# A change to a kernel

A Trainium2 kernel in raw Bass. Each change is traced through the code before it is run; then its result is given, and at the end why.

## The inputs

From the reference program:

~~~python
kernel_name = 'mk_perceiver_d1_seqx_r8_4dff60'
~~~

The reference program's inputs, by name, type and shape:

~~~text
x: float32 [64, 64, 128]
ctx_1024: float32 [64, 128, 128]
L0_xattn_Wq: float32 [128, 128]
L0_xattn_bq: float32 [128]
L0_xattn_Wk: float32 [128, 128]
L0_xattn_bk: float32 [128]
L0_xattn_Wv: float32 [128, 128]
L0_xattn_bv: float32 [128]
L0_xattn_Wo: float32 [128, 128]
L0_xattn_bo: float32 [128]
L0_xattn_gamma: float32 [128]
L0_xattn_beta: float32 [128]
L0_attn_Wq: float32 [128, 128]
L0_attn_bq: float32 [128]
L0_attn_Wk: float32 [128, 128]
L0_attn_bk: float32 [128]
L0_attn_Wv: float32 [128, 128]
L0_attn_bv: float32 [128]
L0_attn_Wo: float32 [128, 128]
L0_attn_bo: float32 [128]
L0_ffn_shared_w1: float32 [512, 128]
L0_ffn_shared_w2: float32 [128, 512]
L0_ffn_experts_w1: float32 [8, 512, 128]
L0_ffn_experts_w2: float32 [8, 128, 512]
L0_ffn_gate_w: float32 [8, 128]
~~~

## The kernel

This version passes the check below. Parts that the changes do not touch are left out, as marked.

~~~python
import numpy as np
import concourse.bass as bass
from concourse import mybir
from contextlib import ExitStack
F32 = mybir.dt.float32
F16 = mybir.dt.float16
BF16 = mybir.dt.bfloat16
U32 = mybir.dt.uint32
I32 = mybir.dt.int32
ALU = mybir.AluOpType
ACT = mybir.ActivationFunctionType
AX = mybir.AxisListType
B, S, SK, D = 64, 64, 128, 128
HEADS = 16
HD = D // HEADS
P = 128
EPS = 1e-5
E, HID = 8, 512
XSCALE = float(HD) ** -0.5
ASCALE = float(D) ** -0.5
MASKED = -1e30
CONSTS = 57
NT = B * S // P
HALVES = 16
PAIRS = 2
CB = 4
GROUPS = 4
JH = 4
UNITS = PAIRS * GROUPS
VW = 2 * HD + 1
NE = E + 1
CH = HID // P
# ... lines 33 to 40 stand in the diff
BU = CH // 2
T = B * S
REGION = T + BR
ROW = D + 2
BLOCKS = -(-((2 * T + E * (BR - 1)) // BR) // 8) * 8
LB = 8
N0 = BEFORE * CH
N1 = N0 + BLOCKS * BU
NU = N1 + (FG - BEFORE) * CH
NOWHERE = 1 << 20
ROWS = ["xbq", "xbk", "xbv", "xbo", "abq", "abk", "abv", "abo", "gamma", "beta"]
MATS = ["xWq", "xWk", "xWv", "xWo", "aWq", "aWk", "aWv", "aWo"]
# ... lines 53 to 61 left out
GATE_STEPS = 9
# ... lines 63 to 69 left out
WSCALE = 256.0
# ... lines 71 to 75 left out
def need(eng, sem, value):
    if not isinstance(value, int) or value > 0:
        eng.wait_ge(sem, value)
def perceiver(nc, x, ctx, mats, rows, sw1, sw2, ew1, ew2, gate_w, out):
    es = ExitStack()
    with es:
        def sb(name, shape, dt=F32):
            return es.enter_context(nc.sbuf_tensor(name, shape, dt))
        def sem(name):
            return es.enter_context(nc.semaphore(name))
        attention = ExitStack()
        def asb(name, shape, dt=F32):
            return attention.enter_context(nc.sbuf_tensor(name, shape, dt))
        x_all = sb("x_all", [P, NT, D])
        x2T_hi = sb("x2T_hi", [P, NT * P], F16)
        x2T_lo = sb("x2T_lo", [P, NT * P], F16)
        rows_of = sb("rows_of", [P, NT, 2, ROW])
        ident = sb("ident", [P, P])
        neg_ident = sb("neg_ident", [P, P], BF16)
        ones_row = sb("ones_row", [1, P])
        head_sel = sb("head_sel", [P, GROUPS, JH])
        head_mask = sb("head_mask", [P, JH])
        causal = sb("causal", [P, P])
        minus_half = sb("minus_half", [P, 2])
# ... lines 100 to 106 stand in the diff
        gateT = vec[:, len(ROWS):len(ROWS) + E]
        gate_hi = sb("gate_hi", [P, E], F16)
        gate_lo = sb("gate_lo", [P, E], F16)
        iota8 = sb("iota8", [P, E])
        before = sb("before", [P, P], F16)
        ones16 = sb("ones16", [P, P], F16)
        region = sb("region", [P, E])
        block_no = sb("block_no", [1, BLOCKS + 1])
        block_no_i = sb("block_no_i", [1, BLOCKS + 1], I32)
        fills = sb("fills", [1, T // BR])
        fills_i = sb("fills_i", [1, T // BR], I32)
        upto = sb("upto", [1, E, E])
        padding = sb("padding", [P, BT, ROW])
        wait_mark = sb("wait_mark", [P, 1])
        w_in = sb("w_in", [P, 4, CH, P])
        W1_hi = sb("W1_hi", [P, NE * HID], F16)
        W1_lo = sb("W1_lo", [P, NE * HID], F16)
        W2_hi = sb("W2_hi", [P, NE * HID], F16)
        W2_lo = sb("W2_lo", [P, NE * HID], F16)
        lg = sb("lg", [P, NT, E])
        top = sb("top", [P, NT, 8])
        idx = sb("idx", [P, NT, 8], U32)
        idxf = sb("idxf", [P, NT, 2])
        g12 = sb("g12", [P, NT, 2])
        gtmp = sb("gtmp", [P, NT])
        chosen = [sb(f"chosen{n}", [P, NT, E], F16) for n in range(2)]
# ... lines 133 to 138 left out
        load = sb("load", [1, E])
        fill = sb("fill", [1, E, T // BR])
# ... lines 141 to 156 left out
        mat_in = asb("mat_in", [P, len(MATS), D])
        WT = asb("WT", [P, len(MATS), D])
# ... lines 159 to 169 left out
        V_hi = [asb(f"V_hi{r}", [P, CB * HEADS // 2, VW], F16) for r in range(2)]
        V_lo = [asb(f"V_lo{r}", [P, CB * HEADS // 2, VW], F16) for r in range(2)]
# ... lines 172 to 198 left out
        h32 = [sb(f"h32_{r}", [P, U_N]) for r in range(RING)]
        h_hi = [sb(f"h_hi{r}", [P, U_N], F16) for r in range(RING)]
        h_lo = [sb(f"h_lo{r}", [P, U_N], F16) for r in range(RING)]
        xrow = [sb(f"xrow{r}", [P, BT, ROW]) for r in range(LB)]
# ... lines 203 to 209 stand in the diff
        T_ps = bank[0:2]
        M_ps = bank[2:4]
        PV_ps = bank[4:6]
        X_ps = bank[6:8]
        XB = {n: X_ps[b] for n, _, _, b in MISC}
        W_ps = bank[2:6]
        G_ps = X_ps[0]
# ... lines 217 to 223 stand in the diff
        setup_pe, setup_ev, setup_dve = sem("setup_pe"), sem("setup_ev"), sem("setup_dve")
        mm = {n: sem(f"mm_{n}") for n in SLOT_OF}
        ev = {n: sem(f"ev_{n}") for n in SLOT_OF}
        m_done, max_done = sem("m_done"), sem("max_done")
        t_done, exp_done = sem("t_done"), sem("exp_done")
        v_done, norm_done, norm_step = sem("v_done"), sem("norm_done"), sem("norm_step")
        p_hi_done, p_lo_dve, p_lo_pool = sem("p_hi_done"), sem("p_lo_dve"), sem("p_lo_pool")
        q_ready, k_hi_ready, v_hi_ready = sem("q_ready"), sem("k_hi_ready"), sem("v_hi_ready")
        qm_hi_ready, qlo_full, qm_lo_ready = sem("qm_hi_ready"), sem("qlo_full"), sem("qm_lo_ready")
        LN = ["x", "y", "x1", "x2"]
        stat = {n: sem(f"stat_{n}") for n in LN}
        vpe_done = {n: sem(f"vpe_{n}") for n in LN}
        rstd_done = {n: sem(f"rstd_{n}") for n in LN}
        normed = {n: sem(f"normed_{n}") for n in LN}
        xb_done, yg_done, x1_done, x1b_done = sem("xb_done"), sem("yg_done"), sem("x1_done"), sem("x1b_done")
        x2_done = ev["z"]
        sm_max, nbias_done, p2_done, rrs_done = sem("sm_max"), sem("nbias_done"), sem("p2_done"), sem("rrs_done")
        x2T_hi_done = sem("x2T_hi_done")
        wt_pe, wt_hi, wt_lo = sem("wt_pe"), sem("wt_hi"), sem("wt_lo")
        lg_ev, gate_step, gate_exp = sem("lg_ev"), sem("gate_step"), sem("gate_exp")
        u_done, silu_done, hhi_done, hlo_done = sem("u_done"), sem("silu_done"), sem("hhi_done"), sem("hlo_done")
        d_done, y_done = sem("d_done"), sem("y_done")
        picked, placed, padded = sem("picked"), sem("placed"), sem("padded")
        table, tables_ready = sem("table"), sem("tables_ready")
        row_step, rows_full, block_seen = sem("row_step"), sem("rows_full"), sem("block_seen")
        listed_done = sem("listed_done")
# ... lines 250 to 256 stand in the diff
        x_v = x.rearrange("(t two) s d -> (two s) t d", two=2)
        out_v = out.rearrange("(t two) s d -> (two s) t d", two=2)
        ctx_v = ctx.rearrange("b k d -> k b d")
        def two_tiles(h):
            return slice(2 * h, 2 * h + 2) if isinstance(h, int) else bass.ds(h * 2, 2)
        def one_tile(h, t):
# ... lines 263 to 270 stand in the diff
                step(i * 2 + 1, 1)
            for h in range(HALVES - 2, HALVES + 2):
                step(h, h % 2)
        def beside(h, s):
            return s if isinstance(h, int) and h == PART_STEP else None
        def weights_at(h, s):
            n = h * UNITS + s - WEIGHTS_FROM if isinstance(h, int) else -1
# ... lines 278 to 288 left out
        def low_part(eng, h, s):
            eng.wait_ge(p_hi_done, UNITS * h + s + 1)
            need(eng, v_done, UNITS * h + s - 3)
            eng.tensor_tensor(p_lo[:, s % 4, :], p32[:, s % 2, :], p_hi[:, s % 4, :],
                              ALU.subtract).then_inc(low_of(h, s)[0], 1)
        def bank_free(eng, name, h):
            at = [n for n, *_ in MISC].index(name)
            own = MISC[at][3]
            for back in list(range(at - 1, -1, -1)) + list(range(len(MISC) - 1, at, -1)):
                n, _, rel, b = MISC[back]
                hh = h + rel - (1 if back > at else 0)
                if b == own and runs(n, hh):
                    eng.wait_ge(ev[n], 1 if n in ONCE else (hh + 1) * (2 if n == "z" else 1))
                    return
        def one(n):
# ... lines 304 to 321 stand in the diff
                load(i * 2 + 1, 1)
            for n in range(2 * NE):
                e = n // 2
                w = ((ew1, ew2)[n % 2][e] if e < E else (sw1, sw2)[n % 2])
                need(sp, wt_pe, n - 3)
                sp.dma_start(w_in[:, n % 4, :, :],
                             w.rearrange("(c p) d -> p c d", p=P) if n % 2 == 0 else w.rearrange("d (c h) -> d c h", h=P)
                             ).then_inc(w_loaded[n % 4], 16)
            sp.wait_ge(consts_pool, CONSTS)
            sp.dma_start(listed[E * REGION:E * REGION + BR, :].rearrange("(a p) d -> p a d", p=P),
                         padding[:, :, :]).then_inc(padded, 16)
            sp.wait_ge(tables_ready, 3)
            for e in range(E):
                first = sp.value_load(pad0[0:1, e:e + 1], min_val=0, max_val=E * REGION - BR)
                sp.dma_start(listed[bass.ds(first, BR), :].rearrange("(a p) d -> p a d", p=P),
                             padding[:, :, :]).then_inc(padded, 16)
            sp.wait_ge(padded, 16 * (E + 1))
            sp.wait_ge(listed_done, 16 * 2 * NT)
            def fetch(i):
                for b in range(LB):
                    need(sp, scattered[b % RING], i * (32 * LB // RING) + 32 * (b // RING - 1))
                    first = sp.value_load(row0[0:1, one(i * LB + b)], min_val=0, max_val=E * REGION)
                    sp.dma_start(xrow[b][:, :, :], listed[bass.ds(first, BR), :].rearrange("(a p) d -> p a d", p=P)
                                 ).then_inc(loaded[b], 16)
            fetch(0)
            with sp.Fori(1, BLOCKS // LB) as i:
                fetch(i)
            for r in range(RING):
# ... lines 350 to 359 stand in the diff
                if g >= BEFORE:
                    sp.wait_ge(y_done, BEFORE + BLOCKS + g - BEFORE + 1)
                sp.dma_start(out_v[:, tiles, :], x_all[:, tiles, :]).then_inc(stored, 16)
            sp.wait_ge(stored, 16 * FG)
        @block.gpsimd
        def _(pool):
            pool.dma_start(gate_in[:, :], gate_w).then_inc(gate_loaded, 16)
            pool.memset(ident[:, :], 0.0).then_inc(consts_pool, 1)
            pool.memset(head_sel[:, :, :], 1.0).then_inc(consts_pool, 1)
            pool.memset(causal[:, :], 0.0).then_inc(consts_pool, 1)
            pool.wait_ge(consts_pool, 3)
            pool.affine_select(out=ident[:, :], in_=ident[:, :], compare_op=ALU.not_equal, fill=1.0, base=0,
                               pattern=[[-1, P]], channel_multiplier=1).then_inc(consts_pool, 1)
            pool.affine_select(out=head_sel[:, :, :], in_=head_sel[:, :, :], compare_op=ALU.is_ge, fill=0.0, base=0,
                               pattern=[[-JH * HD, GROUPS], [-HD, JH]], channel_multiplier=1).then_inc(consts_pool, 1)
            pool.affine_select(out=causal[:, :], in_=causal[:, :], compare_op=ALU.is_ge, fill=MASKED, base=0,
                               pattern=[[-1, P]], channel_multiplier=1).then_inc(consts_pool, 1)
            pool.wait_ge(consts_pool, 6)
            pool.affine_select(out=head_sel[:, :, :], in_=head_sel[:, :, :], compare_op=ALU.is_ge, fill=0.0,
                               base=HD - 1, pattern=[[JH * HD, GROUPS], [HD, JH]],
                               channel_multiplier=-1).then_inc(consts_pool, 1)
            pool.wait_ge(consts_pool, 7)
            pool.memset(causal[S:P, 0:S], MASKED).then_inc(consts_pool, 1)
            pool.wait_ge(consts_pool, 8)
            pool.memset(minus_half[:, :], -0.5).then_inc(consts_pool, 1)
            pool.memset(ones_row[:, :], 1.0).then_inc(consts_pool, 1)
            pool.memset(eps2[:, :], EPS).then_inc(consts_pool, 1)
            for r in range(2):
                pool.memset(V_hi[r][:, :, 2 * HD:VW], 1.0).then_inc(consts_pool, 1)
                pool.memset(V_lo[r][:, :, 2 * HD:VW], 0.0).then_inc(consts_pool, 1)
            for e in range(E):
                pool.memset(iota8[:, e:e + 1], float(e)).then_inc(consts_pool, 1)
                pool.memset(region[:, e:e + 1], float(e * REGION)).then_inc(consts_pool, 1)
                pool.memset(upto[:, e, 0:e + 1], 1.0).then_inc(consts_pool, 1)
                if e < E - 1:
                    pool.memset(upto[:, e, e + 1:E], 0.0).then_inc(consts_pool, 1)
            pool.memset(ones16[:, :], 1.0).then_inc(consts_pool, 1)
            pool.memset(padding[:, :, :], 0.0).then_inc(consts_pool, 1)
            pool.memset(before[:, :], 1.0).then_inc(consts_pool, 1)
            pool.iota(block_no_i[:, :], pattern=[[1, BLOCKS + 1]], base=0, channel_multiplier=0).then_inc(consts_pool, 1)
            pool.iota(fills_i[:, :], pattern=[[BR, T // BR]], base=0, channel_multiplier=0).then_inc(consts_pool, 1)
            for n in range(2):
                pool.iota(rows_of[:, :, n, D:D + 1].bitcast(I32), pattern=[[P, NT], [0, 1]], base=n * T,
                          channel_multiplier=1).then_inc(consts_pool, 1)
            pool.wait_ge(consts_pool, CONSTS - 4)
            pool.affine_select(out=before[:, :], in_=before[:, :], compare_op=ALU.is_gt, fill=0.0, base=0,
                               pattern=[[1, P]], channel_multiplier=-1).then_inc(consts_pool, 1)
            pool.memset(padding[:, :, D:D + 1].bitcast(I32), NOWHERE).then_inc(consts_pool, 1)
            pool.tensor_copy(block_no[:, :], block_no_i[:, :]).then_inc(consts_pool, 1)
            pool.tensor_copy(fills[:, :], fills_i[:, :]).then_inc(consts_pool, 1)
            def root(n, h):
                i = LN.index(n)
                pool.wait_ge(stat[n], h * 4 + 4)
                need(pool, normed[n], h * 2)
                pool.tensor_tensor(vpe[:, i, :], mv[:, i, :, 1], eps2[:, :], ALU.add).then_inc(vpe_done[n], 1)
                pool.wait_ge(vpe_done[n], h + 1)
                pool.tensor_tensor(rstd[:, i, :], vpe[:, i, :], minus_half[:, :], ALU.pow).then_inc(rstd_done[n], 1)
            def send(part, m):
# ... lines 418 to 423 left out
                pool.indirect_dma_start(out=listed[:, :], out_offset=bass.IndirectOffsetOnAxis(ap=row_no[:, n, t:t + 1], axis=0),
                                        in_=rows_of[:, t, n, :], in_offset=None).then_inc(listed_done, 16)
            sent = [0]
            def step(h, r):
                for s in range(UNITS):
# ... lines 429 to 447 left out
                    if s == 4 and valid(h - 1):
# ... lines 449 to 456 left out
                        pool.tensor_tensor(x1[1 - r][:, :, :], yg[:, :, :], xb[:, :, :], ALU.add).then_inc(x1_done, 1)
                    if s == 5 and valid(h - 1):
                        root("x1", h - 1)
                        pool.wait_ge(x1_done, h)
                        pool.tensor_tensor(x1b[1 - r][:, :, :], x1[1 - r][:, :, :],
                                           bcast[:, 1:2, :].broadcast_to([P, 2, D]), ALU.add).then_inc(x1b_done, 1)
                    if s == 0 and valid(h - 3):
                        root("x2", h - 3)
                    if s == 7 and valid(h):
                        pool.wait_ge(x_in, (h + 1) * 16)
# ... lines 467 to 474 stand in the diff
            for m in range(2 * (PARTS[1][1] - PARTS[1][0])):
                send(1, m)
            def scatter(i):
                for b in range(LB):
                    pool.wait_ge(y_done, i * LB + BEFORE + b + 1)
                    need(pool, block_seen, i * LB + b)
                    pool.tensor_tensor(wait_mark[:, :], eps2[:, 0:1], eps2[:, 0:1], ALU.add).then_inc(block_seen, 1)
                    for t in range(BT):
                        pool.indirect_dma_start(out=results[:, :],
                                                out_offset=bass.IndirectOffsetOnAxis(ap=xrow[b][:, t, D:D + 1].bitcast(U32), axis=0),
                                                in_=y_sb[b % RING][:, t, :], in_offset=None,
                                                bounds_check=2 * T - 1, oob_is_err=False).then_inc(scattered[b % RING], 16)
            scatter(0)
# ... lines 488 to 510 stand in the diff
            def weights_hi(n):
                act.wait_ge(wt_pe, n + 1)
                dst = (W1_hi, W2_hi)[n % 2]
                act.activation(dst[:, n // 2 * HID:n // 2 * HID + HID], W_ps[n % 4][:, :], ACT.Copy, scale=WSCALE).then_inc(wt_hi, 1)
            def second_weight(part):
                tiles = slice(*PARTS[part])
                act.wait_ge(gate_step, GATE_STEPS * part + 1)
                act.activation(gtmp[:, tiles], g12[:, tiles, 0], ACT.Exp).then_inc(gate_exp, 1)
# ... lines 519 to 521 left out
            def step(h, r):
# ... lines 523 to 597 left out
            def unit(n, k):
                act.wait_ge(u_done, n + 1)
                need(act, hlo_done, n - RING + 1)
                act.activation(h32[k % RING][:, :], U_ps[k % RING][:, :], ACT.Silu, scale=1.0 / WSCALE).then_inc(silu_done, 1)
                act.wait_ge(silu_done, n + 1)
                need(act, d_done, n - RING + 1)
                act.activation(h_hi[k % RING][:, :], h32[k % RING][:, :], ACT.Copy).then_inc(hhi_done, 1)
            def block_in(j, b):
                act.wait_ge(xT_pe, j + 1)
                if not isinstance(j, int) or j > 1:
                    act.wait_ge(u_done, j * BU + (N0 - 2 * BU + BU))
                act.activation(xT_hi[b % 2][:, :], X_ps[b % 2][:, 0:BR], ACT.Copy).then_inc(xT_hi_done, 1)
            def routed(i, end):
                for b in range(LB):
                    for q in range(BU):
# ... lines 613 to 619 stand in the diff
            second_weight(1)
            for n in range(EARLY * CH, N0):
                if n == N0 - BU:
                    block_in(0, 0)
                unit(n, n)
            routed(0, False)
            with act.Fori(1, BLOCKS // LB - 1) as i:
                routed(i, False)
            routed(BLOCKS // LB - 1, True)
            for n in range(N1, NU):
# ... lines 630 to 647 stand in the diff
                dve.memset(scratch[:, 2 * i:2 * i + 1], 0.0)
                for t in range(2):
                    dve.bn_stats(st[:, i, t, :], src[:, t, :]).then_inc(stat[n], 1)
# ... lines 651 to 654 left out
            def normalise(n, h, src, dst):
# ... lines 656 to 658 left out
                for t in range(2):
                    dve.tensor_scalar(dst[:, t, :], src[:, t, :], mv[:, i, t, 0:1], rstd[:, i, t:t + 1],
                                      ALU.subtract, ALU.mult).then_inc(normed[n], 1)
# ... lines 662 to 666 left out
            def route(part, stage):
# ... lines 668 to 670 left out
                base = GATE_STEPS * part
# ... lines 672 to 734 left out
            def step(h, r):
# ... lines 736 to 833 left out
            def block_in(j, b):
                dve.wait_ge(xT_hi_done, j + 1)
                dve.tensor_tensor(xT_lo[b % 2][:, :], X_ps[b % 2][:, 0:BR], xT_hi[b % 2][:, :],
                                  ALU.subtract).then_inc(xT_lo_done, 1)
            def block_out(i, b):
                dve.wait_ge(d_done, i * (LB * BU) + N0 + b * BU + BU)
                need(dve, scattered[b % RING], i * (32 * LB // RING) + 32 * (b // RING))
                for t in range(BT):
                    last = dve.tensor_scalar(y_sb[b % RING][:, t, :], Y_ps[b % 2][:, t * D:t * D + D],
                                             xrow[b][:, t, D + 1:D + 2], None, ALU.mult)
                last.then_inc(y_done, 1)
            def shared_out(g):
                dve.wait_ge(d_done, (g + 1) * CH if g < BEFORE else N1 + (g - BEFORE + 1) * CH)
                tiles = x_all[:, g * GT:g * GT + GT, :]
# ... lines 848 to 858 stand in the diff
                tiles = x_all[:, g * GT:g * GT + GT, :]
                dve.tensor_tensor(tiles, tiles, buf[:, 0, :, :], ALU.add).then_inc(routed_added, 1)
            def routed(i, first, end):
                for b in range(LB):
                    for q in range(BU):
# ... lines 864 to 870 stand in the diff
                                block_out(i if b else i - 1, (b - 1) % LB)
            def shared_before(first, end):
                for n in range(first, end):
# ... lines 874 to 882 stand in the diff
                route(1, stage)
            dve.wait_ge(table, 1)
            dve.tensor_tensor(fill[:, :, :], load[:, :].unsqueeze(2).broadcast_to([1, E, T // BR]),
                              fills[:, :].unsqueeze(1).broadcast_to([1, E, T // BR]), ALU.is_gt).then_inc(table, 1)
            dve.tensor_tensor(pad0[:, :], load[:, :], region[0:1, :], ALU.add).then_inc(tables_ready, 1)
            dve.wait_ge(table, 2)
            dve.tensor_reduce(nblocks[:, :], fill[:, :, :], AX.X, ALU.add).then_inc(table, 1)
            dve.wait_ge(table, 3)
            dve.tensor_tensor(t88[:, :, :], nblocks[:, :].unsqueeze(1).broadcast_to([1, E, E]), upto[:, :, :],
                              ALU.mult).then_inc(table, 1)
            dve.wait_ge(table, 4)
            dve.tensor_reduce(last_block[:, :], t88[:, :, :], AX.X, ALU.add).then_inc(table, 1)
# ... lines 895 to 899 left out
            dve.tensor_tensor(t408[:, :, :], passed[:, :, :], nblocks[:, :].unsqueeze(1).broadcast_to([1, BLOCKS + 1, E]),
                              ALU.mult).then_inc(table, 1)
            dve.wait_ge(table, 8)
            dve.tensor_reduce(b_first[:, :], t408[:, :, :], AX.X, ALU.add).then_inc(table, 1)
            dve.tensor_scalar(w_col[:, :], b_exp[:, :], float(HID), None, ALU.mult).then_inc(tables_ready, 1)
            dve.wait_ge(table, 9)
            dve.tensor_tensor(b_row[:, :], block_no[:, :], b_first[:, :], ALU.subtract).then_inc(table, 1)
            dve.wait_ge(table, 10)
            dve.tensor_scalar(b_first[:, :], b_exp[:, :], float(REGION), None, ALU.mult).then_inc(table, 1)
            dve.wait_ge(table, 11)
            dve.scalar_tensor_tensor(b_row[:, :], b_row[:, :], float(BR), b_first[:, :], ALU.mult, ALU.add).then_inc(table, 1)
            dve.wait_ge(table, 12)
            dve.tensor_scalar(row0[:, :], b_row[:, :], float(E * REGION), None, ALU.min).then_inc(tables_ready, 1)
            shared_before(EARLY * CH, N0)
            routed(0, True, False)
# ... lines 915 to 927 stand in the diff
            shared_out(FG - 1)
# ... lines 929 to 956 stand in the diff
                x = XB[name]
                if name == "xnT":
                    pe.wait_ge(normed["x"], 2 * h + 2)
                    for t in range(2):
                        last = pe.transpose(x[:, t * P:t * P + P], xn[:, t, :], ident[:, :])
                if name == "ctxT":
                    pe.wait_ge(ctx_loaded, 16 * h + 16)
                    for b in range(CB):
# ... lines 965 to 1049 left out
            def step(h, r):
# ... lines 1051 to 1138 left out
            def shared_up(n):
                g, c = (n // CH) if n < N0 else BEFORE + (n - N1) // CH, n % CH
                tokens = slice(g * GT * P, (g + 1) * GT * P)
                up(n, n, lambda _: slice(E * HID + c * P, E * HID + c * P + P), (x2T_hi[:, tokens], x2T_lo[:, tokens]), U_N)
# ... lines 1143 to 1147 left out
            def block_rows(j, b, i):
                need(pe, xT_lo_done, j - 1)
                pe.wait_ge(loaded[b % LB], (i + b // LB) * 16 + 16)
                for t in range(BT):
                    last = pe.transpose(X_ps[b % 2][:, t * P:t * P + P], xrow[b % LB][:, t, 0:D], ident[:, :])
                last.then_inc(xT_pe, 1)
            def weights_of(j):
                return pe.value_load(w_col[0:1, one(j)], min_val=0, max_val=E * HID)
            def routed_up(i, b, q, col):
                j = i * LB + b
                if q == 0:
                    pe.wait_ge(xT_hi_done, j + 1)
                    pe.wait_ge(xT_lo_done, j + 1)
                up(i * (LB * BU) + N0 + b * BU + q, b * BU + q, lambda c: bass.ds(col + (q * BU + c) * P, P),
                   (xT_hi[b % 2][:, :], xT_lo[b % 2][:, :]), BR)
            def routed_down(i, b, q, col):
                if q == 0:
                    pe.wait_ge(y_done, i * LB + BEFORE + b - 1)
# ... lines 1166 to 1204 stand in the diff
            for name in ("x2T", "x1T", "z"):
                pe.wait_ge(ev[name], HALVES)
# ... lines 1207 to 1219 stand in the diff
          "aWq": "L0_attn_Wq", "aWk": "L0_attn_Wk", "aWv": "L0_attn_Wv", "aWo": "L0_attn_Wo",
          "xbq": "L0_xattn_bq", "xbk": "L0_xattn_bk", "xbv": "L0_xattn_bv", "xbo": "L0_xattn_bo",
          "abq": "L0_attn_bq", "abk": "L0_attn_bk", "abv": "L0_attn_bv", "abo": "L0_attn_bo",
          "gamma": "L0_xattn_gamma", "beta": "L0_xattn_beta"}
# ... lines 1224 to 1238 left out
~~~

## The check

Each version is built for the chip and then run in the instruction-level simulator with its race detector on. The run must end, and the outputs must be finite and agree with the reference within bounds. A version can fail by a data race, a semaphore race, a deadlock, NaN or inf, wrong values, a read of memory that it has not written, or a refusal by the build. The simulator fills memory that was never written with NaN and refuses most reads of bytes that still belong to an earlier tile.

## Change 1, to the kernel above

~~~diff
--- before.py
+++ after.py
@@ -33,8 +33,9 @@
 RING = 4
 GT = 4
 FG = NT // GT
+AHEAD = 3
 EARLY = 3
-BEFORE = 4
+BEFORE = 6
 BT = 2
 BR = BT * P
 U_N = GT * P
@@ -100,7 +101,6 @@
         eps2 = sb("eps2", [P, 2])
         scratch = sb("scratch", [P, 8])
         row_in = sb("row_in", [len(ROWS), D])
-        row1 = sb("row1", [1, 4, D])
         vec = sb("vec", [P, len(ROWS) + E])
         bcast = sb("bcast", [P, 4, D])
         gate_in = sb("gate_in", [E, D])
@@ -203,7 +203,7 @@
         xT_hi = [sb(f"xT_hi{r}", [P, BR], F16) for r in range(2)]
         xT_lo = [sb(f"xT_lo{r}", [P, BR], F16) for r in range(2)]
         y_sb = [sb(f"y_sb{r}", [P, BT, D]) for r in range(RING)]
-        yt = [sb(f"yt{r}", [P, 2, GT, D]) for r in range(2)]
+        yt = [sb(f"yt{g}", [P, 2, GT, D]) for g in range(FG)]
         listed = nc.dram_tensor("listed", (E * REGION + BR, ROW), F32).ap()
         results = nc.dram_tensor("results", (2 * T, D), F32).ap()
         bank = [es.enter_context(nc.psum_tensor(f"bank{n}", [P, 512], F32)) for n in range(8)]
@@ -217,7 +217,8 @@
         U_ps = bank[0:4]
         Y_ps = bank[4:6]
         R_ps = X_ps[0]
-        mats_in, rows_in, x_in, ctx_loaded = sem("mats_in"), sem("rows_in"), sem("x_in"), sem("ctx_loaded")
+        x_mats_in, a_mats_in = sem("x_mats_in"), sem("a_mats_in")
+        rows_in, x_in, ctx_loaded = sem("rows_in"), sem("x_in"), sem("ctx_loaded")
         w_loaded = [sem(f"w_loaded{r}") for r in range(4)]
         gate_loaded, gate_split = sem("gate_loaded"), sem("gate_split")
         consts, consts_pool = sem("consts"), sem("consts_pool")
@@ -250,7 +251,7 @@
         loaded = [sem(f"loaded{r}") for r in range(LB)]
         xT_pe, xT_hi_done, xT_lo_done = sem("xT_pe"), sem("xT_hi_done"), sem("xT_lo_done")
         scattered = [sem(f"scattered{r}") for r in range(RING)]
-        yt_loaded = [sem(f"yt_loaded{r}") for r in range(2)]
+        yt_loaded = [sem(f"yt_loaded{g}") for g in range(FG)]
         yt_summed, odd_summed, routed_added = sem("yt_summed"), sem("odd_summed"), sem("routed_added")
         stored = sem("stored")
         block = es.enter_context(nc.Block())
@@ -263,8 +264,10 @@
             return slice(2 * h + t, 2 * h + t + 1) if isinstance(h, int) else bass.ds(h * 2 + t, 1)
         def half_cols(h):
             return slice(2 * P * h, 2 * P * (h + 1)) if isinstance(h, int) else bass.ds(h * (2 * P), 2 * P)
-        def most_steps(eng, step):
+        def most_steps(eng, step, setup):
             for h in range(-2, 4):
+                if h == 0:
+                    setup()
                 step(h, h % 2)
             with eng.Fori(2, (HALVES - 2) // 2) as i:
                 step(i * 2, 0)
@@ -304,18 +307,26 @@
             return slice(n, n + 1) if isinstance(n, int) else bass.ds(n, 1)
         @block.sync
         def _(sp):
-            for n, m in enumerate(mats):
-                sp.dma_start(mat_in[:, n, :], m).then_inc(mats_in, 16)
-            def load(h, r):
+            def load_mats(first, sem_):
+                for n in range(first, first + 4):
+                    sp.dma_start(mat_in[:, n, :], mats[n]).then_inc(sem_, 16)
+            def load_x(h):
                 tiles = two_tiles(h)
-                batches = slice(CB * h, CB * h + CB) if isinstance(h, int) else bass.ds(h * CB, CB)
                 need(sp, x_in, 16 * h)
                 sp.dma_start(x_all[:, tiles, :], x_v[:, tiles, :]).then_inc(x_in, 16)
+            def load_ctx(h, r):
+                batches = slice(CB * h, CB * h + CB) if isinstance(h, int) else bass.ds(h * CB, CB)
                 need(sp, mm["ctxT"], h - 1)
                 need(sp, ctx_loaded, 16 * h)
                 sp.dma_start(ctx_in[:, r, :, :],
                              ctx_v[:, batches, :]).then_inc(ctx_loaded, 16)
-            load(0, 0)
+            def load(h, r):
+                load_x(h)
+                load_ctx(h, r)
+            load_x(0)
+            load_mats(0, x_mats_in)
+            load_ctx(0, 0)
+            load_mats(4, a_mats_in)
             load(1, 1)
             with sp.Fori(1, HALVES // 2) as i:
                 load(i * 2, 0)
@@ -350,10 +361,8 @@
                 sp.wait_ge(scattered[r], 32 * (BLOCKS // RING))
             res = results.rearrange("(n t p) d -> p n t d", p=P, n=2)
             for g in range(FG):
-                if g >= 2:
-                    sp.wait_ge(routed_added, g - 1)
                 for n in range(2):
-                    sp.dma_start(yt[g % 2][:, n, :, :], res[:, n, g * GT:g * GT + GT, :]).then_inc(yt_loaded[g % 2], 16)
+                    sp.dma_start(yt[g][:, n, :, :], res[:, n, g * GT:g * GT + GT, :]).then_inc(yt_loaded[g], 16)
             for g in range(FG):
                 tiles = slice(g * GT, g * GT + GT)
                 sp.wait_ge(routed_added, g + 1)
@@ -467,8 +476,10 @@
                         need(pool, x1_done, h)
                         pool.tensor_tensor(xb[:, :, :], x_all[:, two_tiles(h), :],
                                            bcast[:, 3:4, :].broadcast_to([P, 2, D]), ALU.add).then_inc(xb_done, 1)
-            pool.wait_ge(setup_dve, 3)
-            most_steps(pool, step)
+            def setup():
+                pool.wait_ge(setup_dve, 3)
+            pool.wait_ge(setup_dve, 1)
+            most_steps(pool, step, setup)
             step(HALVES + 2, 0)
             for m in range(sent[0], 2 * (PARTS[0][1] - PARTS[0][0])):
                 send(0, m)
@@ -488,23 +499,25 @@
             with pool.Fori(1, BLOCKS // LB) as i:
                 scatter(i)
             for g in range(0, FG, 2):
-                pool.wait_ge(yt_loaded[0], 32 * (g // 2 + 1))
-                pool.tensor_tensor(yt[0][:, 0, :, :], yt[0][:, 0, :, :], yt[0][:, 1, :, :],
+                pool.wait_ge(yt_loaded[g], 32)
+                pool.tensor_tensor(yt[g][:, 0, :, :], yt[g][:, 0, :, :], yt[g][:, 1, :, :],
                                    ALU.add).then_inc(yt_summed, 1)
         @block.scalar
         def _(act):
             for n, v in enumerate(rows):
                 act.dma_start(row_in[n:n + 1, :], v.rearrange("(a n) -> a n", a=1)).then_inc(rows_in, 16)
-            for n, name in enumerate(("xbo", "abo", "gamma", "beta")):
-                act.dma_start(row1[:, n, :], rows[ROWS.index(name)].rearrange("(a n) -> a n", a=1)).then_inc(rows_in, 16)
-            for n in range(2):
-                act.wait_ge(setup_pe, n + 1)
-                act.activation(WT[:, 4 * n:4 * n + 4, :], X_ps[n][:, :], ACT.Copy).then_inc(setup_ev, 1)
-            act.wait_ge(setup_pe, 3)
-            act.activation(vec[:, :], X_ps[0][:, 0:len(ROWS) + E], ACT.Copy).then_inc(setup_ev, 1)
-            act.wait_ge(setup_pe, 4)
-            act.activation(bcast[:, :, :], X_ps[1][:, :], ACT.Copy).then_inc(setup_ev, 1)
-            act.wait_ge(setup_ev, 3)
+            act.wait_ge(consts_pool, 1)
+            act.activation(wait_mark[:, :], eps2[:, 0:1], ACT.Exp).then_inc(setup_ev, 0)
+            act.wait_ge(setup_pe, 1)
+            act.activation(WT[:, 0:4, :], T_ps[0][:, :], ACT.Copy).then_inc(setup_ev, 1)
+            act.wait_ge(setup_pe, 2)
+            act.activation(vec[:, :], T_ps[1][:, 0:len(ROWS) + E], ACT.Copy).then_inc(setup_ev, 1)
+            act.wait_ge(setup_ev, 2)
+            def setup():
+                act.wait_ge(setup_pe, 3)
+                act.activation(WT[:, 4:8, :], T_ps[0][:, :], ACT.Copy).then_inc(setup_ev, 1)
+                act.wait_ge(setup_pe, 4)
+                act.activation(bcast[:, :, :], T_ps[1][:, :], ACT.Copy).then_inc(setup_ev, 1)
             def col(name):
                 n = ROWS.index(name)
                 return vec[:, n:n + 1]
@@ -613,7 +626,7 @@
                         if q == 0 and not (end and b == LB - 1):
                             block_in(i * LB + b + 1, b + 1)
                         unit(i * (LB * BU) + N0 + b * BU + q, b * BU + q)
-            most_steps(act, step)
+            most_steps(act, step, setup)
             for n in range(EARLY * CH):
                 unit(n, n)
             step(HALVES + 2, 0)
@@ -630,18 +643,19 @@
                 unit(n, n)
         @block.vector
         def _(dve):
-            dve.wait_ge(consts_pool, CONSTS)
+            dve.wait_ge(consts_pool, 9)
             dve.tensor_reduce(head_mask[:, :], head_sel[:, :, :].rearrange("p a j -> p j a"), AX.X,
                               ALU.add).then_inc(setup_dve, 1)
             dve.tensor_scalar(neg_ident[:, :], ident[:, :], -1.0, None, ALU.mult).then_inc(setup_dve, 1)
-            dve.wait_ge(setup_ev, 3)
-            dve.tensor_scalar(gate_hi[:, :], gateT, WSCALE, None, ALU.mult).then_inc(gate_split, 1)
-            dve.wait_ge(gate_split, 1)
-            dve.scalar_tensor_tensor(gate_lo[:, :], gateT, WSCALE, gate_hi[:, :], ALU.mult, ALU.subtract).then_inc(gate_split, 1)
-            dve.wait_ge(setup_ev, 4)
-            dve.wait_ge(setup_pe, 5)
-            dve.tensor_tensor(bcast[:, 0:2, :], bcast[:, 0:2, :],
-                              X_ps[0][:, 0:2 * D].rearrange("p (n d) -> p n d", d=D), ALU.add).then_inc(setup_dve, 1)
+            def setup():
+                dve.wait_ge(setup_ev, 2)
+                dve.tensor_scalar(gate_hi[:, :], gateT, WSCALE, None, ALU.mult).then_inc(gate_split, 1)
+                dve.wait_ge(gate_split, 1)
+                dve.scalar_tensor_tensor(gate_lo[:, :], gateT, WSCALE, gate_hi[:, :], ALU.mult, ALU.subtract).then_inc(gate_split, 1)
+                dve.wait_ge(setup_ev, 4)
+                dve.wait_ge(setup_pe, 5)
+                dve.tensor_tensor(bcast[:, 0:2, :], bcast[:, 0:2, :],
+                                  PV_ps[0][:, 0:2 * D].rearrange("p (n d) -> p n d", d=D), ALU.add).then_inc(setup_dve, 1)
             def statistics(n, h, src):
                 i = LN.index(n)
                 need(dve, normed[n], h * 2)
@@ -848,11 +862,11 @@
                 dve.scalar_tensor_tensor(tiles, Y_ps[g % 2][:, :].rearrange("p (t d) -> p t d", d=D), 1.0 / WSCALE, tiles,
                                          ALU.mult, ALU.add).then_inc(y_done, 1)
             def routed_in(g):
-                buf = yt[g % 2]
+                buf = yt[g]
                 if g % 2 == 0:
                     dve.wait_ge(yt_summed, g // 2 + 1)
                 else:
-                    dve.wait_ge(yt_loaded[1], 32 * (g // 2 + 1))
+                    dve.wait_ge(yt_loaded[g], 32)
                     dve.tensor_tensor(buf[:, 0, :, :], buf[:, 0, :, :], buf[:, 1, :, :], ALU.add).then_inc(odd_summed, 1)
                     dve.wait_ge(odd_summed, g // 2 + 1)
                 dve.wait_ge(y_done, g + 1 + (BLOCKS if g >= BEFORE else 0))
@@ -864,7 +878,7 @@
                         if q == 0 and not (end and b == LB - 1):
                             block_in(i * LB + b + 1, b + 1)
                         unit(i * (LB * BU) + N0 + b * BU + q, b * BU + q)
-                        if q == 0:
+                        if q == BU - 1:
                             if first and b == 0:
                                 shared_out(BEFORE - 1)
                             else:
@@ -874,9 +888,9 @@
                     if n == N0 - BU:
                         block_in(0, 0)
                     unit(n, n)
-                    if n % CH == 0 and n > 0:
+                    if n % CH == 1 and n > 1:
                         shared_out(n // CH - 1)
-            most_steps(dve, step)
+            most_steps(dve, step, setup)
             shared_before(0, EARLY * CH)
             step(HALVES + 2, 0)
             for stage in range(6):
@@ -915,13 +929,12 @@
             with dve.Fori(1, BLOCKS // LB - 1) as i:
                 routed(i, False, False)
             routed(BLOCKS // LB - 1, False, True)
-            adds = {N1 + CH + 1: (0,), N1 + CH + 2: (1,), N1 + CH + 3: (2,), N1 + 2 * CH: (3,), N1 + 2 * CH + 1: (4,),
-                    N1 + 2 * CH + 2: (5,), N1 + 3 * CH + 1: (6,)}
+            adds = {N1 + CH + 1: (0,), N1 + CH + 2: (1, 2), N1 + CH + 3: (3, 4, 5, 6)}
             for n in range(N1, NU):
                 unit(n, n)
-                if n == N1:
+                if n == N1 + 1:
                     block_out(BLOCKS // LB - 1, LB - 1)
-                elif (n - N1) % CH == 0:
+                elif (n - N1) % CH == 1:
                     shared_out(BEFORE + (n - N1) // CH - 1)
                 for g in adds.get(n, ()):
                     routed_in(g)
@@ -929,28 +942,36 @@
             routed_in(FG - 1)
         @block.tensor
         def _(pe):
-            pe.wait_ge(consts_pool, CONSTS)
-            pe.wait_ge(mats_in, 16 * len(MATS))
-            for n in range(2):
+            pe.wait_ge(consts_pool, 4)
+            pe.wait_ge(x_mats_in, 16 * 4)
+            for m in range(4):
+                last = pe.transpose(T_ps[0][:, m * P:m * P + P], mat_in[:, m, :], ident[:, :])
+            last.then_inc(setup_pe, 1)
+            pe.wait_ge(rows_in, 16 * len(ROWS))
+            pe.wait_ge(gate_loaded, 16)
+            nv = len(ROWS)
+            pe.transpose(T_ps[1][:, 0:nv], row_in[:, :], ident[0:nv, 0:nv])
+            pe.transpose(T_ps[1][:, nv:nv + E], gate_in[:, :], ident[0:E, 0:E]).then_inc(setup_pe, 1)
+            def setup():
+                pe.wait_ge(a_mats_in, 16 * 4)
+                pe.wait_ge(setup_ev, 1)
                 for m in range(4):
-                    last = pe.transpose(X_ps[n][:, m * P:m * P + P], mat_in[:, 4 * n + m, :], ident[:, :])
+                    last = pe.transpose(T_ps[0][:, m * P:m * P + P], mat_in[:, 4 + m, :], ident[:, :])
                 last.then_inc(setup_pe, 1)
-            pe.wait_ge(rows_in, 16 * (len(ROWS) + 4))
-            pe.wait_ge(gate_loaded, 16)
-            pe.wait_ge(setup_ev, 1)
-            nv = len(ROWS)
-            pe.transpose(X_ps[0][:, 0:nv], row_in[:, :], ident[0:nv, 0:nv])
-            pe.transpose(X_ps[0][:, nv:nv + E], gate_in[:, :], ident[0:E, 0:E]).then_inc(setup_pe, 1)
-            pe.wait_ge(setup_ev, 2)
-            pe.matmul(X_ps[1][:, :], ones_row[:, :], row1[:, :, :], start=True, stop=True).then_inc(setup_pe, 1)
-            pe.wait_ge(setup_ev, 3)
-            for n, (bv, wo) in enumerate((("xbv", "xWo"), ("abv", "aWo"))):
-                c = ROWS.index(bv)
-                last = pe.matmul(X_ps[0][:, n * D:n * D + D], vec[:, c:c + 1].broadcast_to([P, P]),
-                                 WT[:, MATS.index(wo), :], start=True, stop=True)
-            last.then_inc(setup_pe, 1)
-            pe.wait_ge(setup_ev, 4)
-            pe.wait_ge(setup_dve, 3)
+                pe.wait_ge(setup_ev, 2)
+                for n, name in enumerate(("xbo", "abo", "gamma", "beta")):
+                    r = ROWS.index(name)
+                    last = pe.matmul(T_ps[1][:, n * D:n * D + D], ident[0:nv, r:r + 1].broadcast_to([nv, P]), row_in[:, :],
+                                     start=True, stop=True)
+                last.then_inc(setup_pe, 1)
+                pe.wait_ge(setup_ev, 3)
+                for n, (bv, wo) in enumerate((("xbv", "xWo"), ("abv", "aWo"))):
+                    c = ROWS.index(bv)
+                    last = pe.matmul(PV_ps[0][:, n * D:n * D + D], vec[:, c:c + 1].broadcast_to([P, P]),
+                                     WT[:, MATS.index(wo), :], start=True, stop=True)
+                last.then_inc(setup_pe, 1)
+                pe.wait_ge(setup_ev, 4)
+                pe.wait_ge(setup_dve, 3)
             def W(name):
                 return WT[:, MATS.index(name), :]
             def shared_bank(name, h):
@@ -1166,39 +1187,39 @@
                 down(i * (LB * BU) + N0 + b * BU + q, b * BU + q, lambda c: bass.ds(col + (q * BU + c) * P, P),
                      Y_ps[b % 2], BR, q == 0, q == BU - 1)
             def routed(i, end):
-                col = weights_of(i * LB)
-                for b in range(LB):
-                    final = end and b == LB - 1
-                    ahead = None if final else weights_of(i * LB + b + 1)
-                    for q in range(BU):
-                        if q == 0 and not (end and b >= LB - 2):
-                            block_rows(i * LB + b + 2, b + 2, i)
-                        if final:
-                            shared_up(N1 + q)
-                        else:
-                            routed_up(i, b + 1, q, ahead)
-                        routed_down(i, b, q, col)
-                    col = ahead
+                for m in range(LB * BU):
+                    b, q = (m + AHEAD) // BU, (m + AHEAD) % BU
+                    if q == 0 and not (end and b >= LB):
+                        col[i * LB + b] = weights_of(i * LB + b)
+                    if q == 0 and not (end and b + 1 >= LB):
+                        block_rows(i * LB + b + 1, b + 1, i)
+                    if end and b >= LB:
+                        shared_up(N1 + m + AHEAD - LB * BU)
+                    else:
+                        routed_up(i, b, q, col[i * LB + b])
+                    routed_down(i, m // BU, m % BU, col[i * LB + m // BU])
             def shared_before(first, end):
                 for n in range(first, end):
-                    if n == N0 - 2 * BU:
+                    m = n + AHEAD - N0
+                    if m == -BU:
                         pe.wait_ge(table, 1)
                         pe.wait_ge(ev["rank"], 2)
-                        block_rows(0, 0, 0)
-                    if n == N0 - BU:
-                        block_rows(1, 1, 0)
-                    if n < N0 - BU:
-                        shared_up(n + BU)
+                    if m >= -BU and m % BU == 0:
+                        block_rows(m // BU + 1, m // BU + 1, 0)
+                    if m < 0:
+                        shared_up(n + AHEAD)
                     else:
-                        if n == N0 - BU:
+                        if m == 0:
                             pe.wait_ge(tables_ready, 2)
-                            ahead = weights_of(0)
-                        routed_up(0, 0, n - (N0 - BU), ahead)
+                        if m % BU == 0:
+                            col[m // BU] = weights_of(m // BU)
+                        routed_up(0, m // BU, m % BU, col[m // BU])
                     shared_down(n)
-            most_steps(pe, step)
+            col = {}
+            most_steps(pe, step, setup)
             pe.wait_ge(exp_done, UNITS * HALVES)
             pe.wait_ge(wt_lo, 2 * NE)
-            for n in range(BU):
+            for n in range(AHEAD):
                 shared_up(n)
             shared_before(0, EARLY * CH)
             step(HALVES + 2, 0)
@@ -1207,13 +1228,11 @@
             logits(1)
             ranks(1)
             shared_before(EARLY * CH, N0)
-            routed(0, False)
-            with pe.Fori(1, BLOCKS // LB - 1) as i:
-                routed(i, False)
-            routed(BLOCKS // LB - 1, True)
+            for i in range(BLOCKS // LB):
+                routed(i, i == BLOCKS // LB - 1)
             for n in range(N1, NU):
-                if n + BU < NU:
-                    shared_up(n + BU)
+                if n + AHEAD < NU:
+                    shared_up(n + AHEAD)
                 shared_down(n)
     return nc
 _NAMES = {"xWq": "L0_xattn_Wq", "xWk": "L0_xattn_Wk", "xWv": "L0_xattn_Wv", "xWo": "L0_xattn_Wo",
~~~

### Trace

1. The diff, in order.
 - Constants: `AHEAD = 3` is new, `BEFORE` goes 4 to 6, so N0 goes 16 to 24.
 - SBUF: `row1` is dropped, and `yt` goes from 2 to FG = 8 buffers with one `yt_loaded` each.
 - Semaphores: `mats_in` becomes `x_mats_in` and `a_mats_in`.
 - `most_steps` calls `setup()` before step 0.
 - SP: matrix loads are split around the x and ctx loads, and the `routed_added` wait before the yt loads is gone.
 - Pool: waits `setup_dve` 1, then 3 inside `setup`; the sums are indexed by g.
 - ACT: a new Exp reads `eps2` and writes `wait_mark`; evacuations now read T_ps.
 - DVE: its wait falls from CONSTS to 9, setup is deferred, and shared_out and block_out move by one unit.
 - PE: its wait falls from CONSTS to 4, setup is deferred, and bcast is made from ident and row_in.
 - PE: up runs three units ahead of down, and the routed loop is unrolled.

2. Pool's `consts_pool` count. Three memsets reach 3. The affine_selects of ident, head_sel and causal are 4, 5, 6. The second head_sel select is 7 and the causal corner is 8. Then minus_half is 9, ones_row 10, and `pool.memset(eps2[:, :], EPS)` is 11. V columns take it to 15, the eight-expert loop adds 31 for 46, and ones16, padding, before, two iotas and two rows_of iotas reach 53. Four more give 57 = CONSTS.

3. PE's wait of 4. It uses ident, whose select is the fourth increment. Increments 1 to 3 are waited for before it is issued. The Trainium skill's tensor engine page gives GPSIMD as strict FIFO per Q7, and completion needs all cores, so 4 covers ident. DVE's 9 comes after the wait for 8, so head_sel and ident are both finished. These two close.

4. ACT's opening. The lines are `act.wait_ge(consts_pool, 1)` and `act.activation(wait_mark[:, :], eps2[:, 0:1], ACT.Exp).then_inc(setup_ev, 0)`. Who writes eps2 before this read? The only printed writer is Pool's memset, increment 11. The wait is met at 1, when only ident has been cleared. ACT's earlier lines are the row DMAs, which wait on nothing. Pool's memset waits only on `consts_pool` 8, which ACT never raises. So nothing orders the memset before the read, nor the read before the memset.

5. Could something later supply the order? Pool's first cross-engine wait after the constants is `setup_dve` 1, after the memset. ACT's next wait, `setup_pe` 1, is after the read. Neither lies between the two accesses. The Exp adds 0 to `setup_ev`, so its own completion is not signalled either. Both touch eps2 column 0 on all 128 partitions, the memset as a write. This does not close: an unordered write and read of SBUF. Depending on timing the read comes before or after the write of 1e-5. wait_mark feeds nothing printed, so a stray value there would not reach the outputs.

6. wait_mark is also written by Pool in `scatter`. That comes far later, after `y_done`, whose chain passes through ACT's later units, so it is a lesser matter.

7. Setup on T_ps. PE writes T_ps[0] (four transposes, setup_pe 1) and T_ps[1] (vec, setup_pe 2). In `setup`, it waits for `setup_ev` 1 before rewriting T_ps[0], and 2 before T_ps[1]. ACT makes those increments by reading the banks. The third and fourth evacuations wait for setup_pe 3 and 4. PV_ps[0] is read by DVE after setup_pe 5. The bcast matmul reads `ident[0:10, r]` broadcast to [10, 128] against row_in [10, 128], which selects row r on every partition, with K = 10 and 128 columns. Four such outputs fill 512 fp32, one bank. Whether steps -2 and -1 leave T_ps in use falls in lines left out.

8. Removed CONSTS waits. V ones columns, causal, iota8 and the rest are written by Pool before its steps. DVE's `normalise` depends on rstd from Pool's `root`, and PE depends on `normed["x"]`, so later consumers are ordered after the Pool constants in the printed chain.

9. Pipeline, U ring of 4. PE issues up(0..2), then up(n+3), down(n). Up(n+3) reuses the slot of n-1, already read by ACT's Silu in unit(n-1), for which down(n-1) waits earlier in PE order. With N0 = 24: at n = 19, m = -2, so block_rows(0); at n = 21, m = 0, weights_of(0) and block_rows(1); at n = 23, up(0, 1, 0) and block_rows(2), which needs xT_lo_done 1. block_in(0) is at n = 22 on ACT and DVE; its xT_pe 1 was raised at n = 19. Down for block 0 waits y_done 5, from shared_out(4) at DVE n = 21, and that needs d_done 20. No cycle appears.

10. Middle and last trips. In `routed`, m = 0 gives b = 1, q = 1 with col[1] set at n = 23. For m = 15, (18) is b = 9, q = 0, so col[i*8+9] is stored, and the next trip starts at its b = 1, q = 1 with that key present. At the end, m = 13 gives b = 8 and shared_up(N1 + 0), m = 15 gives N1 + 2, and the tail continues at N1 + 3. DVE's block_out of the last block is at N1 + 1, before shared_out(6) at N1 + 5.

11. yt. Each g has its own buffer and gets two DMAs, 32 in all; Pool sums even g after 32, DVE odd g after 32. adds cover g 0 to 6 and the tail g 7. Growth is 6 × 4 KiB less row1's 2 KiB, so 22 KiB; the total cannot be formed because allocations are left out, which leaves some risk.

12. Weighing. The pipeline and bank changes hold where visible. The eps2 read in steps 4 and 5 has no order with its writer on any schedule, and the detector should meet it near the start. Secondary forms are a read of unwritten `eps2` by that Exp, or a build refusal for space. The forecast is a data race on eps2.

Verdict before the run: it fails with a data race (chance of passing: 10 in 100).

### Result

The version failed with a data race.

~~~text
RaceCondition: Single-core race (core 0)
READ(eps2) without proper synchronization with prior op WRITE(eps2) which is Pool instruction #17, but this READ is only synchronized with Pool instructions through #6.
Prior Instruction I-629 :  PL Memset out=[dt.float32@eps2_set:[[2, 128], [1, 2]]] mode=Const constant=925353388  update:S[consts_pool]++1
Current Instruction I-1558 : ACT Activation out=[dt.float32@wait_mark_set:[[1, 128], [1, 1]]] in=[dt.float32@eps2_set:[[2, 128], [1, 1]], 0, 1, 0] func=ActivationFunctionType.Exp  update:S[setup_ev]+=0
~~~

## Trying a fix

Step 4 found this. The message's WRITE(eps2), Pool instruction #17, is the memset that makes increment 11 of `consts_pool`; the READ is the added ACT Exp behind a wait for 1. The wait must count 11.

~~~diff
--- before.py
+++ after.py
@@ -507,5 +507,5 @@
             for n, v in enumerate(rows):
                 act.dma_start(row_in[n:n + 1, :], v.rearrange("(a n) -> a n", a=1)).then_inc(rows_in, 16)
-            act.wait_ge(consts_pool, 1)
+            act.wait_ge(consts_pool, 11)
             act.activation(wait_mark[:, :], eps2[:, 0:1], ACT.Exp).then_inc(setup_ev, 0)
             act.wait_ge(setup_pe, 1)
~~~

A wait for 11 includes the eps2 memset, whose increment follows those of ident through ones_row. Pool reaches it without waiting on ACT, so no deadlock arises, and no space or count changes. The later Pool write of wait_mark stays ordered through the y_done chain. The remaining risk is a fault hidden behind this one, such as the use of T_ps in left-out steps -2 and -1; the visible pipeline counts agree. Chance of passing: 82 in 100.

The patched version stopped with an error in the simulator.

~~~text
AssertionError: I-1558 : ACT Activation out=[dt.float32@wait_mark_set:[[1, 128], [1, 1]]] in=[dt.float32@eps2_set:[[2, 128], [1, 1]], 0, 1, 0] func=ActivationFunctionType.Exp  update:S[setup_ev]+=0 changes semaphore setup_ev (id: 114) by zero: no wait can observe that update
~~~

### A second try, on top of the first

The first fault is gone: the race on eps2 is no longer reported, and a second one that it hid now shows at the same Exp. The message names I-1558, the ACT activation from eps2 into wait_mark, whose update is `setup_ev` plus zero. The change's `.then_inc(setup_ev, 0)` brings this about, and the simulator refuses an update that no wait can observe. The real increments of `setup_ev` are WT and vec before `setup`, making 2, then WT and bcast, making 4; the waits of PE, ACT and DVE for 1 to 4 count only those. The repair has to remove the empty update without shifting that count. An increment of 1 would let PE's wait for 1 pass before WT is evacuated, so the update is dropped. No other printed line adds zero.

~~~diff
--- before.py
+++ after.py
@@ -508,5 +508,5 @@
                 act.dma_start(row_in[n:n + 1, :], v.rearrange("(a n) -> a n", a=1)).then_inc(rows_in, 16)
             act.wait_ge(consts_pool, 11)
-            act.activation(wait_mark[:, :], eps2[:, 0:1], ACT.Exp).then_inc(setup_ev, 0)
+            act.activation(wait_mark[:, :], eps2[:, 0:1], ACT.Exp)
             act.wait_ge(setup_pe, 1)
             act.activation(WT[:, 0:4, :], T_ps[0][:, :], ACT.Copy).then_inc(setup_ev, 1)
~~~

The Exp no longer updates a semaphore, so the refusal has no cause, and `setup_ev` still ends at 4. Nothing waits on the Exp's own result; later ACT increments stand after it and lead through y_done to Pool's write of wait_mark, as with the DVE tile writes in `block_out` that carry no increment. What remains is a further hidden fault in the deferred setup, where T_ps use in left-out steps cannot be checked. Chance of passing: 80 in 100.

The patched version passed the check.

The run confirms that the two one-line edits together pass the check; the patched version was not run on a chip. The wait for 11 cures the race, since `eps2` is the eleventh increment, and dropping the zero update removes an update that nothing could observe. The Exp stays; it only waits behind more Pool constants. The second edit was tested only on top of the first. It removes no race and moves no count: the kernel's work stays the same, and the edit only meets the simulator's refusal. The `y_done` chain that both tries name for `wait_mark` runs partly through left-out lines, such as those of `down`. Setting `eps2` earlier in Pool, with the later counts adapted, would be another place (not run).

## Why change 1 failed

The rule that decides the race is the message's: a read needs proper synchronization with the earlier write, here by a wait. Before the change ACT's opening had no read of `eps2`, so no such wait was needed there.

The second rule is the simulator's: an instruction may not update a semaphore by zero, because no wait can observe that update. The kernel before the change had no such line. The race stopped the run first and hid this refusal.

On a chip the order of the failing version would be just as open, but no printed line reads `wait_mark`, so the stray value would likely reach no output (not run).

The trace in hindsight. The forecast was right. Steps 4 and 5 decided it: increment 11 against a wait for 1, with no later wait between the two accesses. Recounted, step 2 holds: 8 + 3 + 4 + 31 + 7 + 4 = 57. The numbers in steps 9 to 11 hold as well, such as `block_rows(0)` at n = 19 and 24 − 2 = 22 KiB.

Step 5 saw that the Exp adds 0 to `setup_ev`, but took it only as a missing signal and not as a fault of its own; the first try kept that line and met the refusal.

Step 8 leans on the left-out waits of `normalise`, and step 7 leaves open whether steps -2 and -1 use T_ps. The failing run settles the space doubt, since that version was built and reached the simulator, but not the T_ps, ring or routed parts. The patched version keeps those parts as the change wrote them, and its pass shows no fault in them under this check.

To carry over. When a change adds an early read of a constant on another engine, count the increments up to that constant's own write and compare the sum with the wait, even if the result is thrown away. Then look at what the new instruction signals: an update by zero signals nothing, and the simulator refuses it.
